# Down projection reworked to full-bank 512-column matmuls over an interleaved high/low weight tile, with two-step accumulation and a new bank plan for the last rows

A Trainium2 kernel in raw Bass, reviewed for correctness before it was run.

## The reference

~~~python
import numpy as np
import jax
import jax.numpy as jnp
def _softmax(x, axis=-1):
    return jax.nn.softmax(x, axis=axis)
def _gelu(x):
    return jax.nn.gelu(x, approximate=True)
def _silu(x):
    return jax.nn.silu(x)
def _sigmoid(x):
    return jax.nn.sigmoid(x)
def _layernorm(x, axis=-1, eps=1e-05):
    m = jnp.mean(x, axis=axis, keepdims=True)
    v = jnp.var(x, axis=axis, keepdims=True)
    return (x - m) / jnp.sqrt(v + eps)
def _scatter_add(tgt, idx, src, axis=0):
    return tgt.at[idx].add(src)
def _segment_sum(src, seg, n):
    return jax.ops.segment_sum(src, seg, n)
kernel_name = 'mk_xattn_ffn_d1_seqx_r4_c1189e'
def setup_inputs(seed: int=0):
    np.random.seed(seed)
    _w = jnp.asarray
    def _rec_inputs():
        import jax
        import jax.numpy as jnp
        _rk = jax.random.key(seed)
        x = -0.0003929 + 0.9999 * jax.random.normal(jax.random.fold_in(_rk, 1), (16, 112, 256), jnp.float32)
        _lenS = 112 - jax.random.randint(jax.random.fold_in(_rk, 7), (16,), 0, max(1, 112 // 4) + 1, jnp.int32)
        _lenS2 = 375 - jax.random.randint(jax.random.fold_in(_rk, 8), (16,), 0, max(1, 375 // 4) + 1, jnp.int32)
        _ctx_1024P = jax.random.normal(jax.random.fold_in(_rk, 11), (16, 16, 256), jnp.float32)
        _ctx_1024c = jax.random.dirichlet(jax.random.fold_in(_rk, 511), 0.3 * jnp.ones((16,), jnp.float32), (16, 375))
        _ctx_1024t = jnp.einsum('bsk,bkd->bsd', _ctx_1024c, _ctx_1024P)
        _ctx_1024t = _ctx_1024t * jax.lax.rsqrt(jnp.mean(jnp.square(_ctx_1024t)) + 1e-12) * 0.953939
        ctx_1024 = 2.81802e-05 + 1.00001 * (_ctx_1024t + 0.3 * jax.random.normal(jax.random.fold_in(_rk, 611), (16, 375, 256), jnp.float32))
        return (x, ctx_1024)
    x, ctx_1024 = _rec_inputs()
    def _L0_xattn_setup():
        import jax, jax.numpy as jnp
        import numpy as np
        DIM = 256
        B, TQ, TK = (8, 512, 512)
        key = jax.random.key(seed)
        ks = jax.random.split(key, 8)
        s = 1.0 / np.sqrt(DIM)
        return {'texto': jax.random.normal(ks[0], (B, TQ, DIM), dtype=jnp.float32), 'imagen': jax.random.normal(ks[1], (B, TK, DIM), dtype=jnp.float32), 'Wq': jax.random.normal(ks[2], (DIM, DIM), dtype=jnp.float32) * s, 'bq': jnp.zeros((DIM,), dtype=jnp.float32), 'Wk': jax.random.normal(ks[3], (DIM, DIM), dtype=jnp.float32) * s, 'bk': jnp.zeros((DIM,), dtype=jnp.float32), 'Wv': jax.random.normal(ks[4], (DIM, DIM), dtype=jnp.float32) * s, 'bv': jnp.zeros((DIM,), dtype=jnp.float32)}
    _L0_xattn_all = _L0_xattn_setup()
    _L0_xattn_in = {k: v for k, v in _L0_xattn_all.items() if k in ('Wq', 'bq', 'Wk', 'bk', 'Wv', 'bv')}
    del _L0_xattn_all
    def _L0_ffn_setup():
        import jax, jax.numpy as jnp
        import numpy as np
        B, S, H = (2, 256, 256)
        E, F = (8, 1024)
        GATE_TEMP = 0.1
        key = jax.random.key(seed)
        ks = jax.random.split(key, 6)
        s_h = 1.0 / np.sqrt(H)
        s_f = 1.0 / np.sqrt(F)
        return {'hidden_states': jax.random.normal(ks[0], (B, S, H), dtype=jnp.float32), 'w_router': jax.random.normal(ks[1], (H, E), dtype=jnp.float32) * s_h, 'w_gating': jax.random.normal(ks[2], (H, E), dtype=jnp.float32) * s_h, 'w_gate': jax.random.normal(ks[3], (E, H, F), dtype=jnp.float32) * s_h, 'w_up': jax.random.normal(ks[4], (E, H, F), dtype=jnp.float32) * s_h, 'w_down': jax.random.normal(ks[5], (E, F, H), dtype=jnp.float32) * s_f}
    _L0_ffn_all = _L0_ffn_setup()
    _L0_ffn_in = {k: v for k, v in _L0_ffn_all.items() if k in ('w_router', 'w_gating', 'w_gate', 'w_up', 'w_down')}
    del _L0_ffn_all
    return {'x': x, 'ctx_1024': ctx_1024, 'L0_xattn_Wq': _L0_xattn_in['Wq'], 'L0_xattn_bq': _L0_xattn_in['bq'], 'L0_xattn_Wk': _L0_xattn_in['Wk'], 'L0_xattn_bk': _L0_xattn_in['bk'], 'L0_xattn_Wv': _L0_xattn_in['Wv'], 'L0_xattn_bv': _L0_xattn_in['bv'], 'L0_ffn_w_router': _L0_ffn_in['w_router'], 'L0_ffn_w_gating': _L0_ffn_in['w_gating'], 'L0_ffn_w_gate': _L0_ffn_in['w_gate'], 'L0_ffn_w_up': _L0_ffn_in['w_up'], 'L0_ffn_w_down': _L0_ffn_in['w_down']}
def reference(x, ctx_1024, L0_xattn_Wq, L0_xattn_bq, L0_xattn_Wk, L0_xattn_bk, L0_xattn_Wv, L0_xattn_bv, L0_ffn_w_router, L0_ffn_w_gating, L0_ffn_w_gate, L0_ffn_w_up, L0_ffn_w_down):
    import jax
    import jax.numpy as jnp
    def _L0_xattn_ref(texto, imagen, Wq, bq, Wk, bk, Wv, bv):
        import jax, jax.numpy as jnp
        import numpy as np
        DIM = 256
        B, TQ, TK = (8, 512, 512)
        q = texto @ Wq + bq
        k = imagen @ Wk + bk
        v = imagen @ Wv + bv
        scale = 1.0 / jnp.sqrt(jnp.asarray(texto.shape[-1], dtype=q.dtype))
        scores = jnp.einsum('bqd,bkd->bqk', q, k) * scale
        attn = jax.nn.softmax(scores, axis=-1)
        return jnp.einsum('bqk,bkd->bqd', attn, v)
    def _L0_ffn_ref(hidden_states, w_router, w_gating, w_gate, w_up, w_down):
        import jax, jax.numpy as jnp
        import numpy as np
        B, S, H = (2, 256, 256)
        E, F = (8, 1024)
        GATE_TEMP = 0.1
        x = hidden_states
        router_probs = jax.nn.softmax(jnp.einsum('bsh,he->bse', x, w_router), axis=-1)
        gate_weights = jax.nn.softmax(jnp.einsum('bsh,he->bse', x, w_gating) / GATE_TEMP, axis=-1)
        g = jnp.einsum('bsh,ehf->ebsf', x, w_gate)
        u = jnp.einsum('bsh,ehf->ebsf', x, w_up)
        h = jax.nn.silu(g) * u
        expert_out = jnp.einsum('ebsf,efh->ebsh', h, w_down)
        cw = router_probs * gate_weights
        cw = cw / (jnp.sum(cw, axis=-1, keepdims=True) + 1e-09)
        out = jnp.einsum('ebsh,bse->bsh', expert_out, cw)
        return out
    x = x + _L0_xattn_ref(_layernorm(x, axis=-1), ctx_1024, L0_xattn_Wq, L0_xattn_bq, L0_xattn_Wk, L0_xattn_bk, L0_xattn_Wv, L0_xattn_bv)
    x = x + _L0_ffn_ref(_layernorm(x, axis=-1), L0_ffn_w_router, L0_ffn_w_gating, L0_ffn_w_gate, L0_ffn_w_up, L0_ffn_w_down)
    return x
_drawn_inputs = setup_inputs
def setup_inputs(seed=0):
    import zlib
    import numpy as np
    out = dict(_drawn_inputs(seed))
    spreads = {'L0_xattn_bq': (0.0, 0.312), 'L0_xattn_bk': (0.0, 0.8), 'L0_xattn_bv': (0.0, 0.1)}
    factors = {}
    for name, (base, spread) in spreads.items():
        noise = np.random.default_rng([zlib.crc32(name.encode()), seed]).standard_normal(out[name].shape)
        drawn = base * np.exp(spread * noise) if base else spread * noise
        out[name] = jnp.asarray(drawn.astype(out[name].dtype))
    for name, factor in factors.items():
        out[name] = (out[name] * factor).astype(out[name].dtype)
    return out
~~~

## The kernel before

This version passed the check below.

Parts that the change does not touch are left out, as marked.

~~~python
import concourse.bass as bass
from concourse import mybir
from contextlib import ExitStack
def xattn_ffn_kernel(nc, x, ctx, wq, bq, wk, bk, wv, bv, w_router, w_gating, w_gate, w_up, w_down, out):
    fp32, fp32r = mybir.dt.float32, mybir.dt.float32r
    ALU, ACT, AX = mybir.AluOpType, mybir.ActivationFunctionType, mybir.AxisListType
    B, TQ, D = x.shape
    TK = ctx.shape[1]
    E, _, F = w_gate.shape
    P = 128
    DK = D // P
    KT = 3
    KP = TK // KT
    SK = TK + TK % 2
    PAIRS = B // 2
    TP = 2 * TQ
    T = B * TQ
    CP = 2
    TC = T // (2 * CP)
    TH = 2 * TC
    RT = TH // P
    TILES = CP * RT
    HALVES = 2
    FT = F // HALVES // P
    FPAIRS = FT // 2
    SETS = E * HALVES
    GROUPS = SETS * CP
    QUADS = GROUPS * FPAIRS
    X2_BANK = 7
    PLAIN = CP * FPAIRS
    HSLOTS = 4
    SCALE = float(D) ** -0.5
    EPS = 1e-5
    TEMP = 0.1
    DMA = 16
    A11, A12, S4, A22, S1, S3, S2 = range(7)
    A21 = S4
    PLAIN_B = {(1, 2): 0, (1, 1): 1, (2, 2): 2, (2, 1): 3}
    PLAIN_A = {(1, 1): A11, (1, 2): A12, (2, 1): A21, (2, 2): A22}
    TILES_C = ((1, 1), (1, 2), (2, 1), (2, 2))
    B11, B22, B21, T1, T2, T3, T4 = range(7)
    PRODUCTS = {1: (A11, B11), 2: (A12, B21), 3: (S4, B22), 4: (A22, T4), 5: (S1, T1), 6: (S2, T2), 7: (S3, T3)}
    PROD = {p: i + 1 for i, p in enumerate((1, 6, 5, 2, 7, 4, 3))}
    U2_SUM, U3_SUM, C22_SUM, C21_SUM, C12_SUM = range(1, 6)
    HID11, HID22, HID21, HID12 = range(1, 5)
    x_v = x.rearrange("b q d -> q b d")
    out_v = out.rearrange("b q d -> (b q) d").rearrange("(i p) d -> p i d", p=P)
    ctx_v = ctx.rearrange("(n two) (p t) d -> n p two (t d)", two=2, t=KT)
    gate_v = w_gate.rearrange("e (k p) f -> e p k f", p=P)
    up_v = w_up.rearrange("e (k p) f -> e p k f", p=P)
    down_v = w_down.rearrange("e (h t p) d -> e h p t d", p=P, h=HALVES)
    x1_dram = nc.dram_tensor("x1_dram", (T, D), fp32).ap()
    x1_pairs = x1_dram.rearrange("(n b q) d -> n q b d", b=2, q=TQ)
    x1_tiles = x1_dram.rearrange("(i p) d -> p i d", p=P)
    es = ExitStack()
    with es:
        def sb(name, shape, dt=fp32):
            return es.enter_context(nc.sbuf_tensor(name, shape, dt))
        def sem(name):
            return es.enter_context(nc.semaphore(name))
        def at_least(engine, semaphore, count):
            if count > 0:
                engine.wait_ge(semaphore, count)
        ident = sb("ident", [P, P])
        b_raw = sb("b_raw", [P, 2, DK])
# ... lines 66 to 107 left out
        PLAIN_AT = [(c - 1, (r - 1) * TC) for r, c in TILES_C]
        CT, PT, CN = 2 * DK * SK, 2 * KT * TQ, 2 * KT * D
        sizes = [CT, CT] + [DK * TP] * 4 + [DK * D] * 2 + [CN, CN, PT, PT, CN, CN] + [DK * TP] * 2 + [DK * D] * 2
        starts = [sum(sizes[:i]) for i in range(len(sizes) + 1)]
        HS, WD = 2 * 2 * TH, 2 * FT * D
        arena = sb("arena", [P, max(starts[-1], HSLOTS * HS + WD)], fp32r)
        part = [arena[:, a:b] for a, b in zip(starts, starts[1:])]
        ct_hi, ct_lo = [v.rearrange("p (b k n) -> p b k n", b=2, k=DK) for v in part[0:2]]
        xt_hi, xt_lo, q_hi, q_lo, at_hi, at_lo = [v.rearrange("p (k t) -> p k t", k=DK) for v in part[2:6] + part[14:16]]
        bk_cols = part[14].rearrange("p (k s q) -> p k s q", k=DK, s=2)
        m_hi, m_lo, wv_hi, wv_lo = [v.rearrange("p (k n) -> p k n", k=DK) for v in part[6:8] + part[16:18]]
        pt_hi, pt_lo = [v[0:KP, :].rearrange("p (b t q) -> p b t q", b=2, t=KT) for v in part[10:12]]
        cn_hi, cn_lo = [[v[0:KP, :].rearrange("p (b t d) -> p b t d", b=2, t=KT) for v in (part[a], part[b])]
                        for a, b in ((8, 12), (9, 13))]
        hs = [arena[:, a:a + HS].rearrange("p (l j t) -> p l j t", l=2, j=2) for a in (0, HS, 2 * HS + WD, 3 * HS + WD)]
        wd = arena[:, 2 * HS:2 * HS + WD].rearrange("p (l t d) -> p l t d", l=2, t=FT)
        bn1 = sb("bn1", [TQ, B, 6])
        mv1 = sb("mv1", [TQ, B, 3])
        power_c = sb("power_c", [TQ, B])
        var1, rstd1, shift1, bias1 = (sb(n, [TQ, B]) for n in ("var1", "rstd1", "shift1", "bias1"))
        bn2 = sb("bn2", [TQ, 2, 2, 6])
        mv2 = sb("mv2", [TQ, 2, 2, 3])
        var2, rstd2, q_bk, neg_max, neg_top, mass, inv_mass = (
            sb(n, [TQ, 2, 2]) for n in ("var2", "rstd2", "q_bk", "neg_max", "neg_top", "mass", "inv_mass"))
        logits = sb("logits", [P, TILES, 2 * E])
        lg = sb("lg", [P, TILES * 2, E])
        lg_f = lg[:, :, :].rearrange("p i e -> p (i e)")
        lg_top = sb("lg_top", [P, TILES * 2])
# ... lines 136 to 139 left out
        ps = es.enter_context(nc.psum_tensor("ps", [P, 8, 512], fp32))
# ... lines 141 to 146 left out
        ps_at = ps[:, 6, 0:DK * TP].rearrange("p (k t) -> p k t", k=DK)
        ps_o = ps[0:TQ, 7, :].rearrange("p (b n) -> p b n", b=2)
        ps_x2 = ps[:, X2_BANK, 0:DK * TP].rearrange("p (k t) -> p k t", k=DK)
        ps_l = ps[:, X2_BANK, 0:RT * 2 * E].rearrange("p (i n) -> p i n", i=RT)
        ps_wt = [ps[:, 5 + i, :].rearrange("p (k n) -> p k n", k=DK) for i in range(2)]
        ps_idle = ps[0:TQ, 7, 0:TILES * 2 * E]
        ps_m = ps[:, 3, :].rearrange("p (k n) -> p k n", k=DK)
        ps_b = ps[:, 4, 0:2 * DK].rearrange("p (a two) -> p a two", two=2)
        ps_c0 = ps[0:TQ, 4, 2 * DK:2 * DK + 1]
        ps_plain = [ps[:, i, 0:TC] for i in range(3)]
        g_a, g_x, g_y = [ps[:, i, 0:TC] for i in range(3)]
        u_a, u_x, u_y = [ps[:, 3 + i, 0:TC] for i in range(3)]
        ps_r = [ps[:, 6 + i // 2 % 2, i % 2 * D:(i % 2 + 1) * D] for i in range(RT)]
        ps_end = ps_r[0:4] + [ps[:, i // 2, i % 2 * D:(i % 2 + 1) * D] for i in range(RT - 4)]
        x_parts = [sem(f"x_part{i}") for i in range(4)]
        weights_in, biases_in, router_in = [sem("wq_in"), sem("wk_in")], sem("biases_in"), sem("router_in")
        wv_in, bv_in = sem("wv_in"), sem("bv_in")
        zeros_set, consts_set, lg_cleared = sem("zeros_set"), sem("consts_set"), sem("lg_cleared")
        wt_ready, wt_hi_done, wt_lo_done = sem("wt_ready"), sem("wt_hi_done"), sem("wt_lo_done")
        m_ready, m_hi_done, m_lo_done = sem("m_ready"), sem("m_hi_done"), sem("m_lo_done")
        b_hi_done, b_split_done, b_ready, b_summed, qbias_done, c0_ready, c0_done = (
            sem(n) for n in ("b_hi_done", "b_split_done", "b_ready", "b_summed", "qbias_done", "c0_ready", "c0_done"))
        wv_hi_done, wv_lo_done = sem("wv_hi_done"), sem("wv_lo_done")
        xt_ready, ct_ready, q_ready = sem("xt_ready"), sem("ct_ready"), sem("q_ready")
        scores_ready, pt_ready, mix_ready = sem("scores_ready"), sem("pt_ready"), sem("mix_ready")
        at_ready, o_ready, x2t_ready, logits_ready = sem("at_ready"), sem("o_ready"), sem("x2t_ready"), sem("logits_ready")
# ... lines 173 to 182 left out
        CTX_ROWS = (slice(0, KP - KP % 16), slice(KP - KP % 16, KP))
        ctx_in = [[sem(f"ctx_in{s}{b}") for b in range(2)] for s in range(2)]
        sum13, sum24 = [[sem(f"{n}_{cp}") for cp in range(CP)] for n in ("sum13", "sum24")]
        s3_made, second7_hi, second7_lo = sem("s3_made"), sem("second7_hi"), sem("second7_lo")
        part_hi, part_lo = [{(cp, n): sem(f"{n}_{h}_{cp}") for cp in range(CP) for n in ("first", "second", "s13", "s2", "s4")}
                            for h in ("hi", "lo")]
        cw_step, lg_exp, cw_ready = sem("cw_step"), sem("lg_exp"), sem("cw_ready")
        w_in, t_step, w_hi_done, w_done = [sem("w_in0"), sem("w_in1")], [sem("t_step0"), sem("t_step1")], sem("w_hi_done"), sem("w_done")
        wd_in, wd_hi_done, wd_done = sem("wd_in"), sem("wd_hi_done"), sem("wd_done")
        gate_prod, up_prod, gate_p1, up_p1 = sem("gate_prod"), sem("up_prod"), sem("gate_p1"), sem("up_p1")
        gate_sum, up_sum = sem("gate_sum"), sem("up_sum")
        plain_ready = sem("plain_ready")
        act_done, hid_done, hid_hi_done, hid_lo_done = sem("act_done"), sem("hid_done"), sem("hid_hi_done"), sem("hid_lo_done")
        row_ready, acc_done, stored = sem("row_ready"), sem("acc_done"), sem("stored")
        PARTS = {"first": (A11, slice(0, 3, 2), 2), "second": (A21, slice(1, 4, 2), 2), "s13": (S1, slice(4, 6), 2),
                 "s2": (S2, slice(4, 5), 1), "s4": (S4, slice(5, 6), 1)}
        def split_of(cp, name, tile):
            at, src, n = PARTS[name]
            return tile[:, cp, at:at + n, :], s2_first if (cp, name) == (0, "s2") else xf[:, src, :]
        def raw_set(n):
            if n < 2 or n % 2:
                return w_raw0, w_in[0], 2 * DMA * ((n + 3) // 2)
            return w_raw1, w_in[1], 2 * DMA * (n // 2)
        def three(w_high, w_low, m_high, m_low):
            return [(w_high, m_high), (w_high, m_low), (w_low, m_high)]
        def accumulate(dst, passes, first=True, last=True, onto=False):
            for i, (w, m) in enumerate(passes):
                ins = nc.tensor.matmul(dst, w, m, start=first and i == 0, stop=last and i == len(passes) - 1, skip_group_check=onto)
            return ins
        def low(dst, src, high):
            return nc.vector.tensor_tensor(dst, src, high.bitcast(fp32), ALU.subtract)
        block = es.enter_context(nc.Block())
        @block.sync
        def _(sp):
# ... lines 217 to 233 left out
            def load_down(hn):
                at_least(sp, wd_done, hn)
                if hn == 0:
                    sp.wait_ge(pt_ready, 2 * PAIRS)
                    sp.wait_ge(q_bk_done, PAIRS)
                sp.dma_start(wd_raw, down_v[hn // HALVES, hn % HALVES]).then_inc(wd_in, DMA)
            def load_weights(i):
                sp.dma_start(wqk_raw[i], (wq, wk)[i].rearrange("(k p) n -> p k n", p=P)).then_inc(weights_in[i], DMA)
# ... lines 242 to 244 left out
            def load_biases():
                with nc.allow_non_contiguous_dma("a few short rows"):
                    for i, src in enumerate((bq, bk)):
                        sp.dma_start(b_raw[:, i, :], src.rearrange("(k p) -> p k", p=P)).then_inc(biases_in, DMA)
            def load_wv():
                sp.dma_start(wv_raw, wv.rearrange("(k p) n -> p k n", p=P)).then_inc(wv_in, DMA)
            def load_bv():
                sp.dma_start(bv_all, bv[None, :].broadcast_to((TQ, D))).then_inc(bv_in, DMA)
            def load_router():
                with nc.allow_non_contiguous_dma("a few short rows"):
                    for i, src in enumerate((w_router, w_gating)):
                        sp.dma_start(wr_raw[:, :, i * E:(i + 1) * E], src.rearrange("(k p) n -> p k n", p=P)).then_inc(router_in, DMA)
            load_x(0)
            load_weights(0)
# ... lines 259 to 298 left out
            sp.wait_ge(xn2_done, PAIRS)
            sp.dma_start(acc, x1_tiles).then_inc(acc_in, DMA)
            load_down(1)
            for hn in range(1, SETS):
                if hn + 1 < SETS:
                    load_set(2 * hn + 2)
                    load_set(2 * hn + 3)
                    load_down(hn + 1)
            sp.wait_ge(acc_done, RT * (GROUPS - 1))
            sp.dma_start(out_v[:, 0:RT, :], acc[:, 0:RT, :]).then_inc(stored, DMA)
            for a, b, count in ((4, 6, 2), (0, 2, 4), (2, 4, 6), (6, RT, RT)):
                sp.wait_ge(acc_done, RT * (GROUPS - 1) + count)
                sp.dma_start(out_v[:, RT + a:RT + b, :], acc[:, RT + a:RT + b, :]).then_inc(stored, DMA)
            sp.wait_ge(stored, 5 * DMA)
        @block.gpsimd
        def _(pool):
            def root1(i, rows):
                pool.wait_ge(stats1_done, i + 1)
                nc.gpsimd.tensor_tensor(rstd1[:, rows], var1[:, rows], power_c[:, rows], ALU.pow).then_inc(root1_done, 1)
                pool.wait_ge(root1_done, i + 1)
                nc.gpsimd.tensor_tensor(bias1[:, rows], shift1[:, rows], rstd1[:, rows], ALU.mult).then_inc(bias1_done, 1)
            def root2(p):
                pool.wait_ge(stats2_done, p + 1)
# ... lines 322 to 342 left out
            def low_part(cp, name):
                pool.wait_ge(part_hi[cp, name], 1)
                hi, src = split_of(cp, name, xc_hi)
                lo, _ = split_of(cp, name, xc_lo)
                nc.gpsimd.tensor_tensor(lo, src, hi.bitcast(fp32), ALU.subtract).then_inc(part_lo[cp, name], 1)
            def sum_s4():
                pool.wait_ge(sum13[0], 2)
# ... lines 350 to 854 left out
        def _(ve):
# ... lines 856 to 883 left out
            def query_bias():
                ve.wait_ge(b_ready, 1)
                nc.vector.tensor_reduce(vb_sum[:], ps_b, AX.X, ALU.add).then_inc(b_summed, 1)
                ve.wait_ge(b_summed, 1)
                for j in range(DK):
                    ins = nc.vector.tensor_scalar(qbias[:, j:j + 1], vb_sum[:, j:j + 1], -SCALE, None, ALU.mult)
                ins.then_inc(qbias_done, 1)
            def both_biases():
                ve.wait_ge(c0_ready, 1)
                nc.vector.tensor_scalar(c0[:], ps_c0, SCALE, None, ALU.mult).then_inc(c0_done, 1)
            def xt_low(p):
                ve.wait_ge(xt_hi_done, p + 1)
# ... lines 896 to 917 left out
            def neg_maximum(p, b):
                ve.wait_ge(scores_ready, 2 * p + b + 1)
                nc.vector.tensor_reduce(neg_max[:, p % 2, b:b + 1], ps_s[b][:, 0:TK], AX.X, ALU.min).then_inc(neg_max_done, 1)
            def shift(p, b):
                ve.wait_ge(q_bk_done, p + 1)
                ve.wait_ge(neg_max_done, 2 * p + b + 1)
                both = q_bk[:, p % 2, b:b + 1]
                nc.vector.tensor_scalar(neg_top[:, p % 2, b:b + 1], neg_max[:, p % 2, b:b + 1], both, both,
                                        ALU.subtract, ALU.add).then_inc(neg_top_done, 1)
            def pt_low(p, b):
                ve.wait_ge(pt_hi_done, 2 * p + b + 1)
# ... lines 929 to 936 left out
            def residual1(p):
                ve.wait_ge(o_ready, p + 1)
                ve.wait_ge(bv_added, p + 1)
                rows = xs[:, 2 * p:2 * p + 2, :]
                nc.vector.tensor_tensor(rows, rows, ps_o, ALU.add).then_inc(x1_done, 1)
            def stats2(p):
                at_least(ve, xn2_done, p - 1)
# ... lines 944 to 950 left out
                nc.vector.drain()
                nc.vector.tensor_reduce(var2[:, p % 2, :], mv2[:, p % 2, :, 1:3], AX.X, ALU.add).then_inc(stats2_done, 1)
            def sums_of_pair(p):
                ve.wait_ge(xf_done, p + 1)
# ... lines 955 to 959 left out
            def sums_1_3(cp):
                ve.wait_ge(xf_done, PAIRS // CP * (cp + 1))
                for name in ("s13", "s4"):
                    ve.wait_ge(part_lo[0, name], 1)
                nc.vector.tensor_tensor(xf[:, 4, :], xf[:, 1, :], xf[:, 3, :], ALU.add).then_inc(sum13[cp], 1)
                nc.vector.tensor_tensor(xf[:, 5, :], xf[:, 0, :], xf[:, 1, :], ALU.subtract).then_inc(sum13[cp], 1)
            def sums_2_4(cp):
# ... lines 967 to 973 left out
            def keep_logits(cp):
                ve.wait_ge(logits_ready, cp + 1)
                nc.vector.tensor_copy(logits[:, cp * RT:(cp + 1) * RT, :], ps_l).then_inc(logits_done, 1)
            def plain_hidden(n, i):
                ve.wait_ge(act_done, 4 * n + i + 1)
                ve.wait_ge(plain_ready, 8 * n + 2 * i + 2)
                nc.vector.tensor_tensor(plain_tile[i], plain_tile[i], ps_plain[(8 * n + 2 * i + 1) % 3], ALU.mult).then_inc(hid_done, 1)
            def gate_u2(n):
                ve.wait_ge(gate_p1, n - PLAIN + 1)
                ve.wait_ge(gate_prod, 7 * (n - PLAIN) + PROD[6])
                ve.wait_ge(hid_lo_done if n == PLAIN else hid_done, 4 * n)
                nc.vector.tensor_tensor(g12, g_x, g21, ALU.add).then_inc(gate_sum, 1)
            def gate_u3_c22(n):
                ve.wait_ge(gate_prod, 7 * (n - PLAIN) + PROD[7])
                nc.vector.tensor_tensor(g22, g_x, g21, ALU.add).then_inc(gate_sum, 1)
                ve.wait_ge(gate_sum, 5 * (n - PLAIN) + U3_SUM)
                nc.vector.tensor_tensor(g22, g_y, g22, ALU.add).then_inc(gate_sum, 1)
            def gate_c21_c12(n):
                ve.wait_ge(gate_prod, 7 * (n - PLAIN) + PROD[4])
                nc.vector.tensor_tensor(g21, g_x, g21, ALU.add).then_inc(gate_sum, 1)
                ve.wait_ge(gate_prod, 7 * (n - PLAIN) + PROD[3])
                nc.vector.tensor_tensor(g12, g_y, g12, ALU.add).then_inc(gate_sum, 1)
            def up_u2(n):
                ve.wait_ge(up_p1, n - PLAIN + 1)
                ve.wait_ge(up_prod, 7 * (n - PLAIN) + PROD[6])
# ... lines 999 to 1001 left out
                at_least(ve, hid_lo_done, 4 * (n - 1))
                nc.vector.tensor_tensor(u12[n % 2], u_x, u21[n % 2], ALU.add).then_inc(up_sum, 1)
            def up_u3_c22(n):
                ve.wait_ge(up_prod, 7 * (n - PLAIN) + PROD[7])
                at_least(ve, hid_lo_done, 4 * (n - 1) + HID22)
                nc.vector.tensor_tensor(u22, u_x, u21[n % 2], ALU.add).then_inc(up_sum, 1)
                ve.wait_ge(up_sum, 5 * (n - PLAIN) + U3_SUM)
                nc.vector.tensor_tensor(u22, u_y, u22, ALU.add).then_inc(up_sum, 1)
            def up_c21(n):
                ve.wait_ge(up_prod, 7 * (n - PLAIN) + PROD[4])
                nc.vector.tensor_tensor(u21[n % 2], u_x, u21[n % 2], ALU.add).then_inc(up_sum, 1)
            def up_c12(n):
                ve.wait_ge(up_prod, 7 * (n - PLAIN) + PROD[3])
                nc.vector.tensor_tensor(u12[n % 2], u_y, u12[n % 2], ALU.add).then_inc(up_sum, 1)
            def hidden11(n):
                ve.wait_ge(act_done, 4 * n + HID11)
                ve.wait_ge(up_prod, 7 * (n - PLAIN) + PROD[2])
                nc.vector.tensor_tensor(g11, g11, u_a, ALU.mult).then_inc(hid_done, 1)
            def hidden22(n):
                ve.wait_ge(act_done, 4 * n + HID22)
                ve.wait_ge(up_sum, 5 * (n - PLAIN) + C22_SUM)
                nc.vector.tensor_tensor(u22, g22, u22, ALU.mult).then_inc(hid_done, 1)
            def hidden21(n):
                ve.wait_ge(act_done, 4 * n + HID21)
                ve.wait_ge(up_sum, 5 * (n - PLAIN) + C21_SUM)
                nc.vector.tensor_tensor(u21[n % 2], g21, u21[n % 2], ALU.mult).then_inc(hid_done, 1)
            def hidden12(n):
                ve.wait_ge(act_done, 4 * n + HID12)
                ve.wait_ge(up_sum, 5 * (n - PLAIN) + C12_SUM)
                nc.vector.tensor_tensor(u12[n % 2], g12, u12[n % 2], ALU.mult).then_inc(hid_done, 1)
            def add_plain_rows(i):
                if i == 0:
                    ve.wait_ge(cw_ready, 1)
                    ve.wait_ge(acc_in, DMA)
                add_rows(0, i, ps_r[i])
            def add_rows(g, i, src, made=None):
                e = g // (HALVES * CP)
                tile = g % CP * RT + i
                ve.wait_ge(row_ready, RT * g + (made or min((i // 2 + 1) * 2, RT)))
                nc.vector.scalar_tensor_tensor(acc[:, tile, :], src, cw[:, tile, e:e + 1], acc[:, tile, :],
                                               ALU.mult, ALU.add).then_inc(acc_done, 1)
            def from_top():
                lv = logits[:, :, :].rearrange("p i (two e) -> p (i two) e", two=2)
                ve.wait_ge(logits_done, CP)
                nc.vector.tensor_reduce(lg_top[:], lv, AX.X, ALU.max).then_inc(cw_step, 1)
                ve.wait_ge(cw_step, 1)
                nc.vector.tensor_tensor(lg[:], lv, lg_top[:, :, None].broadcast_to((P, 2 * TILES, E)), ALU.subtract).then_inc(cw_step, 1)
            def shares():
                ve.wait_ge(lg_exp, 1)
                nc.vector.tensor_reduce(lg_sum[:], lg[:], AX.X, ALU.add).then_inc(cw_step, 1)
                ve.wait_ge(cw_step, 3)
                nc.vector.reciprocal(lg_top[:], lg_sum[:]).then_inc(cw_step, 1)
                ve.wait_ge(cw_step, 4)
                nc.vector.tensor_tensor(lg[:], lg[:], lg_top[:, :, None].broadcast_to((P, 2 * TILES, E)), ALU.mult).then_inc(cw_step, 1)
            def combine_weights():
                ve.wait_ge(cw_step, 5)
                lgv = lg[:, :, :].rearrange("p (i two) e -> p i two e", two=2)
                nc.vector.tensor_tensor(cw_raw[:], lgv[:, :, 0, :], lgv[:, :, 1, :], ALU.mult).then_inc(cw_step, 1)
                ve.wait_ge(cw_step, 6)
                nc.vector.tensor_reduce(cw_sum[:], cw_raw[:], AX.X, ALU.add).then_inc(cw_step, 1)
                ve.wait_ge(cw_step, 7)
                nc.vector.tensor_scalar(cw_sum[:], cw_sum[:], 1e-9, None, ALU.add).then_inc(cw_step, 1)
                ve.wait_ge(cw_step, 8)
                nc.vector.reciprocal(lg_sum[:, 0:TILES], cw_sum[:]).then_inc(cw_step, 1)
                ve.wait_ge(cw_step, 9)
                nc.vector.tensor_tensor(cw[:], cw_raw[:], lg_sum[:, 0:TILES, None].broadcast_to((P, TILES, E)), ALU.mult).then_inc(cw_ready, 1)
            nc.vector.memset(lg_f, 0.0).then_inc(lg_cleared, 1)
            stats1(0)
# ... lines 1070 to 1218 left out
            plain_hidden(2, 3)
            add_plain_rows(0)
            add_plain_rows(1)
            add_plain_rows(2)
            add_plain_rows(3)
            plain_hidden(3, 0)
            plain_hidden(3, 1)
            plain_hidden(3, 2)
            plain_hidden(3, 3)
            sums_1_3(1)
            def quad(n):
                g, odd = n // FPAIRS - 1, n % FPAIRS
                gate_u2(n)
                if odd:
                    add_rows(g, 0, ps_r[0])
                    add_rows(g, 1, ps_r[1])
                else:
                    add_rows(g - 1, 4, ps_r[4])
                    add_rows(g - 1, 5, ps_r[5])
                up_u2(n)
                gate_u3_c22(n)
                if odd:
                    add_rows(g, 2, ps_r[2])
                    add_rows(g, 3, ps_r[3])
                up_u3_c22(n)
                if not odd:
                    add_rows(g - 1, 6, ps_r[6])
                gate_c21_c12(n)
                hidden11(n)
                hidden22(n)
                up_c21(n)
                up_c12(n)
                hidden21(n)
                hidden12(n)
                if n == PLAIN:
                    sums_2_4(1)
            for n in range(PLAIN, QUADS):
                quad(n)
            for i in range(4, RT):
                add_rows(GROUPS - 2, i, ps_r[i])
            for i, made in ((4, 2), (5, 2), (0, 4), (1, 4), (2, 6), (3, 6), (6, RT)):
                add_rows(GROUPS - 1, i, ps_end[i], made)
        @block.tensor
        def _(pe):
            def transpose_weights(i):
                pe.wait_ge(consts_set, 1)
                pe.wait_ge(weights_in[i], DMA)
                for et in range(DK):
                    for k in range(DK):
                        ins = nc.tensor.transpose(ps_wt[i][:, et, k * P:(k + 1) * P], wqk_raw[i][:, k, et * P:(et + 1) * P], ident[:])
                ins.then_inc(wt_ready, 1)
            def merged_weights():
                pe.wait_ge(wt_lo_done, 2)
                for it in range(DK):
# ... lines 1273 to 1290 left out
            def both_biases():
                pe.wait_ge(qbias_done, 1)
                pe.wait_ge(b_hi_done, 1)
                accumulate(ps_c0, [(ones, bqk_prod[:, et:et + 1]) for et in range(DK)]).then_inc(c0_ready, 1)
            def transpose_norm(p):
                pe.wait_ge(xn_done, p + 1)
# ... lines 1297 to 1301 left out
            def transpose_ctx(p, b):
                pe.wait_ge(ctx_in[p % 2][b], len(CTX_ROWS) * DMA * (p // 2 + 1))
                at_least(pe, ct_lo_done, 2 * p + b)
                if b == 0:
# ... lines 1306 to 1365 left out
            def transpose_norm2(p):
                pe.wait_ge(xn2_done, p + 1)
                at_least(pe, xf_done, p)
                pe.wait_ge(x1_done, min(p + 2, PAIRS))
                if p in (3, 4):
                    pe.wait_ge(sum13[0], p - 2)
# ... lines 1372 to 1377 left out
            def route(cp, i):
                if i == 0:
                    pe.wait_ge(router_in, 2 * DMA)
                    pe.wait_ge(xf_done, PAIRS // CP * (cp + 1))
                    if cp == 0:
                        pe.wait_ge(sum13[0], 2)
# ... lines 1384 to 1393 left out
            def plain(n, m, i):
# ... lines 1395 to 1400 left out
                if h >= 3:
                    pe.wait_ge(hid_done if h % 2 == 0 else act_done, (h - 3) // 2 + 1)
                if m == 0 and i == 0:
                    pe.wait_ge(w_done, fp + 1)
                    pe.wait_ge(part_lo[cp, "first"], 1)
                r, c = TILES_C[i]
                if r == 2:
# ... lines 1408 to 1410 left out
                accumulate(ps_plain[h % 3], [t for k in (1, 2) for t in
                                             three(w_hi[:, fp, m, PLAIN_B[k, c], :], w_lo[:, fp, m, PLAIN_B[k, c], :],
                                                   xc_hi[:, cp, PLAIN_A[r, k], :], xc_lo[:, cp, PLAIN_A[r, k], :])]).then_inc(plain_ready, 1)
            def product(n, m, p, bank, first):
                cp, fp = n // FPAIRS % CP, n % FPAIRS
                a, b = PRODUCTS[p]
                return accumulate(bank, three(w_hi[:, fp, m, b, :], w_lo[:, fp, m, b, :], xc_hi[:, cp, a, :], xc_lo[:, cp, a, :]),
                                  first=first, onto=not first)
            def gate_1_6_5(n):
# ... lines 1420 to 1426 left out
                if n == PLAIN:
                    pe.wait_ge(act_done, 4 * n)
                    pe.wait_ge(hid_done, 4 * n)
                else:
                    pe.wait_ge(act_done, 4 * (n - 1) + HID11)
                product(n, 0, 1, g_a, True).then_inc(gate_prod, 1)
                at_least(pe, gate_sum, 5 * (n - PLAIN))
                product(n, 0, 6, g_x, True).then_inc(gate_prod, 1)
                product(n, 0, 5, g_y, True).then_inc(gate_prod, 1)
            def gate_2_7(n):
                pe.wait_ge(gate_p1, n - PLAIN + 1)
                product(n, 0, 2, g_a, False).then_inc(gate_prod, 1)
                pe.wait_ge(gate_sum, 5 * (n - PLAIN) + U2_SUM)
                product(n, 0, 7, g_x, False).then_inc(gate_prod, 1)
            def gate_4_3(n):
                pe.wait_ge(gate_sum, 5 * (n - PLAIN) + U3_SUM)
                product(n, 0, 4, g_x, False).then_inc(gate_prod, 1)
                pe.wait_ge(gate_sum, 5 * (n - PLAIN) + C22_SUM)
                product(n, 0, 3, g_y, False).then_inc(gate_prod, 1)
            def up_1_6_5(n):
                if n == PLAIN:
                    pe.wait_ge(pt_lo_done, 2 * PAIRS)
                    pe.wait_ge(mix_done, PAIRS)
                else:
                    pe.wait_ge(hid_done, 4 * (n - 1) + HID11)
                product(n, 1, 1, u_a, True).then_inc(up_prod, 1)
                at_least(pe, up_sum, 5 * (n - PLAIN))
                product(n, 1, 6, u_x, True).then_inc(up_prod, 1)
                product(n, 1, 5, u_y, True).then_inc(up_prod, 1)
            def up_2_7(n):
                pe.wait_ge(up_p1, n - PLAIN + 1)
                product(n, 1, 2, u_a, False).then_inc(up_prod, 1)
                pe.wait_ge(up_sum, 5 * (n - PLAIN) + U2_SUM)
                product(n, 1, 7, u_x, False).then_inc(up_prod, 1)
            def up_4_3(n):
                pe.wait_ge(up_sum, 5 * (n - PLAIN) + U3_SUM)
                product(n, 1, 4, u_x, False).then_inc(up_prod, 1)
                pe.wait_ge(up_sum, 5 * (n - PLAIN) + C22_SUM)
                product(n, 1, 3, u_y, False).then_inc(up_prod, 1)
            def row_passes(g, i, fp):
                h = hs[(FPAIRS * g + fp) % HSLOTS]
                toks = slice(i * P, (i + 1) * P)
                return [t for j in range(2) for t in three(h[:, 0, j, toks], h[:, 1, j, toks],
                                                           wd[:, 0, 2 * fp + 1 - j, :], wd[:, 1, 2 * fp + 1 - j, :])]
            def down(g, i):
                if i == 0:
                    pe.wait_ge(wd_done, g // CP + 1)
                    pe.wait_ge(hid_lo_done, 4 * FPAIRS * (g + 1))
                    if g == 0:
                        pe.wait_ge(at_lo_done, PAIRS)
                if g == 0 and i == 2:
                    pe.wait_ge(x1_done, PAIRS)
                    pe.wait_ge(second7_lo, 1)
                    pe.wait_ge(xf_done, PAIRS)
                    pe.wait_ge(logits_done, CP)
                if i % 2 == 0:
                    at_least(pe, acc_done, RT * g + i - 2 if i > 2 else RT * g - 1 if i == 0 else RT * g)
                accumulate(ps_r[i], [t for fp in range(FPAIRS) for t in row_passes(g, i, fp)]).then_inc(row_ready, 1)
            pe.wait_ge(lg_cleared, 1)
            transpose_weights(0)
            keep_busy(1)
            transpose_weights(1)
            keep_busy(1)
            transpose_norm(0)
            keep_busy(1)
            merged_weights()
            key_bias_row()
            transpose_ctx(0, 0)
            query_bias()
            queries(0)
# ... lines 1497 to 1635 left out
            plain(3, 0, 0)
            plain(3, 1, 0)
            plain(3, 0, 1)
            plain(3, 1, 1)
            plain(3, 0, 2)
            plain(3, 1, 2)
            plain(3, 0, 3)
            plain(3, 1, 3)
            down(0, 4)
            def quad(n):
                g = n // FPAIRS - 1
                gate_1_6_5(n)
                if n % FPAIRS:
                    down(g, 2)
                else:
                    down(g - 1, 5)
                up_1_6_5(n)
                if n % FPAIRS == 0:
                    down(g - 1, 6)
                gate_2_7(n)
                if n % FPAIRS:
                    down(g, 3)
                up_2_7(n)
                gate_4_3(n)
                if n % FPAIRS:
                    down(g, 4)
                up_4_3(n)
                if n % FPAIRS == 0:
                    down(g, 0)
                    down(g, 1)
            for n in range(PLAIN, QUADS):
                quad(n)
            down(GROUPS - 2, 5)
            down(GROUPS - 2, 6)
            g = GROUPS - 1
            last = 4 * (QUADS - 1)
            def last_rows(i, passes, first=False, last=False):
                return accumulate(ps_end[i], passes, first=first, last=last)
            def earlier(i):
                last_rows(i, row_passes(g, i, 0), first=i % 2 == 0)
            def later(i):
                last_rows(i, row_passes(g, i, 1), last=i % 2 == 1 or i == RT - 1).then_inc(row_ready, 1)
            pe.wait_ge(wd_done, SETS)
            pe.wait_ge(hid_lo_done, last)
            pe.wait_ge(act_done, last + HID11)
            pe.wait_ge(gate_sum, 5 * (QUADS - PLAIN))
            for i in range(4, RT):
                earlier(i)
            pe.wait_ge(hid_lo_done, 4 * QUADS)
            for i in (4, 5):
                later(i)
            for a in (0, 2):
                pe.wait_ge(acc_done, RT * g - 1 if a == 0 else RT * g)
                for i in (a, a + 1):
                    earlier(i)
                for i in (a, a + 1):
                    later(i)
            later(6)
_INS = ['x', 'ctx_1024', 'L0_xattn_Wq', 'L0_xattn_bq', 'L0_xattn_Wk', 'L0_xattn_bk', 'L0_xattn_Wv', 'L0_xattn_bv',
        'L0_ffn_w_router', 'L0_ffn_w_gating', 'L0_ffn_w_gate', 'L0_ffn_w_up', 'L0_ffn_w_down']
def kernel(**inputs):
    import numpy as _np
    import concourse.bacc as _bacc
    from concourse import mybir as _mybir
    from concourse.bass_utils import run_bass_kernel_spmd as _run
    nc = _bacc.Bacc("TRN2", target_bir_lowering=False, num_devices=1)
    arrays, args = {}, []
    for name in _INS:
        a = _np.ascontiguousarray(inputs[name])
        arrays[f"in_{name}"] = a
        args.append(nc.dram_tensor(f"in_{name}", a.shape, _mybir.dt.from_np(a.dtype), kind="ExternalInput").ap())
    shape = tuple(inputs['x'].shape)
    args.append(nc.dram_tensor("out_dram", shape, _mybir.dt.from_np(_np.dtype('float32')), kind="ExternalOutput").ap())
# ... lines 1709 to 1711 left out
~~~

## The change

The down projection used three 256-column passes per step (high×high, high×low, low×high). The change interleaves the high and low halves of the down weights so that one 512-column matmul does both passes that share the stationary hidden block, leaving one 256-column pass for the low hidden part. Each wide row tile then fills a whole PSUM bank, and VectorE adds the two column halves to `acc` in two steps ordered by the new `acc_half`. Row slots alternate between banks 6 and 7, and the last group spreads over banks freed by the gate and up products.

~~~diff
--- before.py
+++ after.py
@@ -40,8 +40,9 @@
     TILES_C = ((1, 1), (1, 2), (2, 1), (2, 2))
     B11, B22, B21, T1, T2, T3, T4 = range(7)
     PRODUCTS = {1: (A11, B11), 2: (A12, B21), 3: (S4, B22), 4: (A22, T4), 5: (S1, T1), 6: (S2, T2), 7: (S3, T3)}
     PROD = {p: i + 1 for i, p in enumerate((1, 6, 5, 2, 7, 4, 3))}
+    NARROW = 4
     U2_SUM, U3_SUM, C22_SUM, C21_SUM, C12_SUM = range(1, 6)
     HID11, HID22, HID21, HID12 = range(1, 5)
     x_v = x.rearrange("b q d -> q b d")
     out_v = out.rearrange("b q d -> (b q) d").rearrange("(i p) d -> p i d", p=P)
@@ -119,9 +120,10 @@
         pt_hi, pt_lo = [v[0:KP, :].rearrange("p (b t q) -> p b t q", b=2, t=KT) for v in part[10:12]]
         cn_hi, cn_lo = [[v[0:KP, :].rearrange("p (b t d) -> p b t d", b=2, t=KT) for v in (part[a], part[b])]
                         for a, b in ((8, 12), (9, 13))]
         hs = [arena[:, a:a + HS].rearrange("p (l j t) -> p l j t", l=2, j=2) for a in (0, HS, 2 * HS + WD, 3 * HS + WD)]
-        wd = arena[:, 2 * HS:2 * HS + WD].rearrange("p (l t d) -> p l t d", l=2, t=FT)
+        wd_wide = arena[:, 2 * HS:2 * HS + WD].rearrange("p (t n) -> p t n", t=FT)
+        wd = wd_wide.rearrange("p t (l d) -> p l t d", l=2)
         bn1 = sb("bn1", [TQ, B, 6])
         mv1 = sb("mv1", [TQ, B, 3])
         power_c = sb("power_c", [TQ, B])
         var1, rstd1, shift1, bias1 = (sb(n, [TQ, B]) for n in ("var1", "rstd1", "shift1", "bias1"))
@@ -155,10 +157,12 @@
         ps_c0 = ps[0:TQ, 4, 2 * DK:2 * DK + 1]
         ps_plain = [ps[:, i, 0:TC] for i in range(3)]
         g_a, g_x, g_y = [ps[:, i, 0:TC] for i in range(3)]
         u_a, u_x, u_y = [ps[:, 3 + i, 0:TC] for i in range(3)]
-        ps_r = [ps[:, 6 + i // 2 % 2, i % 2 * D:(i % 2 + 1) * D] for i in range(RT)]
-        ps_end = ps_r[0:4] + [ps[:, i // 2, i % 2 * D:(i % 2 + 1) * D] for i in range(RT - 4)]
+        ps_first = [ps[:, 6 + i // 2, i % 2 * D:(i % 2 + 1) * D] for i in range(NARROW)]
+        ps_rows = [ps[:, 6 + i, :] for i in range(2)]
+        ps_before = ps[:, 0, :]
+        ps_end = [ps[:, i, :] for i in (3, 4, 5, 6, 1, 2, 7)]
         x_parts = [sem(f"x_part{i}") for i in range(4)]
         weights_in, biases_in, router_in = [sem("wq_in"), sem("wk_in")], sem("biases_in"), sem("router_in")
         wv_in, bv_in = sem("wv_in"), sem("bv_in")
         zeros_set, consts_set, lg_cleared = sem("zeros_set"), sem("consts_set"), sem("lg_cleared")
@@ -192,9 +196,9 @@
         gate_prod, up_prod, gate_p1, up_p1 = sem("gate_prod"), sem("up_prod"), sem("gate_p1"), sem("up_p1")
         gate_sum, up_sum = sem("gate_sum"), sem("up_sum")
         plain_ready = sem("plain_ready")
         act_done, hid_done, hid_hi_done, hid_lo_done = sem("act_done"), sem("hid_done"), sem("hid_hi_done"), sem("hid_lo_done")
-        row_ready, acc_done, stored = sem("row_ready"), sem("acc_done"), sem("stored")
+        row_ready, acc_half, acc_done, stored = sem("row_ready"), sem("acc_half"), sem("acc_done"), sem("stored")
         PARTS = {"first": (A11, slice(0, 3, 2), 2), "second": (A21, slice(1, 4, 2), 2), "s13": (S1, slice(4, 6), 2),
                  "s2": (S2, slice(4, 5), 1), "s4": (S4, slice(5, 6), 1)}
         def split_of(cp, name, tile):
             at, src, n = PARTS[name]
@@ -1032,15 +1036,23 @@
             def add_plain_rows(i):
                 if i == 0:
                     ve.wait_ge(cw_ready, 1)
                     ve.wait_ge(acc_in, DMA)
-                add_rows(0, i, ps_r[i])
-            def add_rows(g, i, src, made=None):
-                e = g // (HALVES * CP)
-                tile = g % CP * RT + i
-                ve.wait_ge(row_ready, RT * g + (made or min((i // 2 + 1) * 2, RT)))
-                nc.vector.scalar_tensor_tensor(acc[:, tile, :], src, cw[:, tile, e:e + 1], acc[:, tile, :],
-                                               ALU.mult, ALU.add).then_inc(acc_done, 1)
+                ve.wait_ge(row_ready, (i // 2 + 1) * 2)
+                add(0, i, ps_first[i]).then_inc(acc_done, 1)
+            def add(g, i, src):
+                e, tile = g // (HALVES * CP), g % CP * RT + i
+                return nc.vector.scalar_tensor_tensor(acc[:, tile, :], src, cw[:, tile, e:e + 1], acc[:, tile, :], ALU.mult, ALU.add)
+            def add_half(g, i, src, made=None):
+                ve.wait_ge(row_ready, RT * g + (made or i + 1))
+                add(g, i, src[:, D:2 * D]).then_inc(acc_half, 1)
+            def add_rest(g, i, src, made=None):
+                ve.wait_ge(acc_half, RT * g + (made or i + 1) - NARROW)
+                add(g, i, src[:, 0:D]).then_inc(acc_done, 1)
+            def add_rows(g, i, src=None):
+                bank = ps_rows[(RT * g + i) % 2] if src is None else src
+                add_half(g, i, bank)
+                add_rest(g, i, bank)
             def from_top():
                 lv = logits[:, :, :].rearrange("p i (two e) -> p (i two) e", two=2)
                 ve.wait_ge(logits_done, CP)
                 nc.vector.tensor_reduce(lg_top[:], lv, AX.X, ALU.max).then_inc(cw_step, 1)
@@ -1227,23 +1239,26 @@
             plain_hidden(3, 3)
             sums_1_3(1)
             def quad(n):
                 g, odd = n // FPAIRS - 1, n % FPAIRS
+                if not odd:
+                    add_rows(g - 1, 4)
                 gate_u2(n)
                 if odd:
-                    add_rows(g, 0, ps_r[0])
-                    add_rows(g, 1, ps_r[1])
+                    for i in (0, 1):
+                        add_half(g, i, ps_rows[(RT * g + i) % 2])
+                    for i in (0, 1):
+                        add_rest(g, i, ps_rows[(RT * g + i) % 2])
+                up_u2(n)
+                if odd:
+                    add_rows(g, 2)
                 else:
-                    add_rows(g - 1, 4, ps_r[4])
-                    add_rows(g - 1, 5, ps_r[5])
-                up_u2(n)
+                    add_rows(g - 1, 5)
+                    add_rows(g - 1, 6)
                 gate_u3_c22(n)
                 if odd:
-                    add_rows(g, 2, ps_r[2])
-                    add_rows(g, 3, ps_r[3])
+                    add_rows(g, 3)
                 up_u3_c22(n)
-                if not odd:
-                    add_rows(g - 1, 6, ps_r[6])
                 gate_c21_c12(n)
                 hidden11(n)
                 hidden22(n)
                 up_c21(n)
@@ -1253,12 +1268,17 @@
                 if n == PLAIN:
                     sums_2_4(1)
             for n in range(PLAIN, QUADS):
                 quad(n)
-            for i in range(4, RT):
-                add_rows(GROUPS - 2, i, ps_r[i])
-            for i, made in ((4, 2), (5, 2), (0, 4), (1, 4), (2, 6), (3, 6), (6, RT)):
-                add_rows(GROUPS - 1, i, ps_end[i], made)
+            for i in (4, 5):
+                add_rows(GROUPS - 2, i)
+            add_rows(GROUPS - 2, 6, ps_before)
+            g = GROUPS - 1
+            for n, i in enumerate((4, 5, 0, 1, 2, 3)):
+                add_half(g, i, ps_end[i], n + 1)
+                add_rest(g, i, ps_end[i], n + 1)
+            ve.wait_ge(row_ready, RT * GROUPS)
+            add(g, RT - 1, ps_end[RT - 1][:, 0:D]).then_inc(acc_done, 1)
         @block.tensor
         def _(pe):
             def transpose_weights(i):
                 pe.wait_ge(consts_set, 1)
@@ -1467,8 +1487,20 @@
                 h = hs[(FPAIRS * g + fp) % HSLOTS]
                 toks = slice(i * P, (i + 1) * P)
                 return [t for j in range(2) for t in three(h[:, 0, j, toks], h[:, 1, j, toks],
                                                            wd[:, 0, 2 * fp + 1 - j, :], wd[:, 1, 2 * fp + 1 - j, :])]
+            def wide(dst, g, i, steps, first=True, last=True):
+                toks = slice(i * P, (i + 1) * P)
+                for n, (fp, j) in enumerate(steps):
+                    h, t = hs[(FPAIRS * g + fp) % HSLOTS], 2 * fp + 1 - j
+                    end = last and n == len(steps) - 1
+                    if end:
+                        nc.tensor.matmul(dst[:, 0:D], h[:, 1, j, toks], wd[:, 0, t, :], start=False, stop=False)
+                    ins = nc.tensor.matmul(dst, h[:, 0, j, toks], wd_wide[:, t, :], start=first and n == 0, stop=end)
+                    if not end:
+                        ins = nc.tensor.matmul(dst[:, 0:D], h[:, 1, j, toks], wd[:, 0, t, :], start=False, stop=False)
+                return ins
+            STEPS = [(fp, j) for fp in range(FPAIRS) for j in range(2)]
             def down(g, i):
                 if i == 0:
                     pe.wait_ge(wd_done, g // CP + 1)
                     pe.wait_ge(hid_lo_done, 4 * FPAIRS * (g + 1))
@@ -1478,11 +1510,17 @@
                     pe.wait_ge(x1_done, PAIRS)
                     pe.wait_ge(second7_lo, 1)
                     pe.wait_ge(xf_done, PAIRS)
                     pe.wait_ge(logits_done, CP)
-                if i % 2 == 0:
-                    at_least(pe, acc_done, RT * g + i - 2 if i > 2 else RT * g - 1 if i == 0 else RT * g)
-                accumulate(ps_r[i], [t for fp in range(FPAIRS) for t in row_passes(g, i, fp)]).then_inc(row_ready, 1)
+                r = RT * g + i
+                if r < NARROW:
+                    accumulate(ps_first[i], [t for fp in range(FPAIRS) for t in row_passes(g, i, fp)]).then_inc(row_ready, 1)
+                elif r == RT * (GROUPS - 1) - 1:
+                    pe.wait_ge(act_done, 4 * (QUADS - 1) + HID11)
+                    wide(ps_before, g, i, STEPS).then_inc(row_ready, 1)
+                else:
+                    pe.wait_ge(acc_done, 2 if r == NARROW else r - 1)
+                    wide(ps_rows[r % 2], g, i, STEPS).then_inc(row_ready, 1)
             pe.wait_ge(lg_cleared, 1)
             transpose_weights(0)
             keep_busy(1)
             transpose_weights(1)
@@ -1644,14 +1682,14 @@
             down(0, 4)
             def quad(n):
                 g = n // FPAIRS - 1
                 gate_1_6_5(n)
+                if n % FPAIRS == 0:
+                    down(g - 1, 5)
+                up_1_6_5(n)
                 if n % FPAIRS:
                     down(g, 2)
                 else:
-                    down(g - 1, 5)
-                up_1_6_5(n)
-                if n % FPAIRS == 0:
                     down(g - 1, 6)
                 gate_2_7(n)
                 if n % FPAIRS:
                     down(g, 3)
@@ -1668,30 +1706,27 @@
             down(GROUPS - 2, 5)
             down(GROUPS - 2, 6)
             g = GROUPS - 1
             last = 4 * (QUADS - 1)
-            def last_rows(i, passes, first=False, last=False):
-                return accumulate(ps_end[i], passes, first=first, last=last)
-            def earlier(i):
-                last_rows(i, row_passes(g, i, 0), first=i % 2 == 0)
-            def later(i):
-                last_rows(i, row_passes(g, i, 1), last=i % 2 == 1 or i == RT - 1).then_inc(row_ready, 1)
             pe.wait_ge(wd_done, SETS)
             pe.wait_ge(hid_lo_done, last)
-            pe.wait_ge(act_done, last + HID11)
             pe.wait_ge(gate_sum, 5 * (QUADS - PLAIN))
-            for i in range(4, RT):
-                earlier(i)
+            for i in (4, 5):
+                wide(ps_end[i], g, i, STEPS[0:2], last=False)
+            pe.wait_ge(hid_done, last + HID11)
+            wide(ps_end[0], g, 0, STEPS[0:2], last=False)
             pe.wait_ge(hid_lo_done, 4 * QUADS)
-            for i in (4, 5):
-                later(i)
-            for a in (0, 2):
-                pe.wait_ge(acc_done, RT * g - 1 if a == 0 else RT * g)
-                for i in (a, a + 1):
-                    earlier(i)
-                for i in (a, a + 1):
-                    later(i)
-            later(6)
+            for i in (4, 5, 0):
+                wide(ps_end[i], g, i, STEPS[2:4], first=False).then_inc(row_ready, 1)
+            pe.wait_ge(up_sum, 5 * (QUADS - PLAIN))
+            for i in (1, 2):
+                wide(ps_end[i], g, i, STEPS).then_inc(row_ready, 1)
+            for i, count in ((3, RT * g - 2), (6, RT * g - 1)):
+                pe.wait_ge(acc_done, count)
+                if i < RT - 1:
+                    wide(ps_end[i], g, i, STEPS).then_inc(row_ready, 1)
+                else:
+                    accumulate(ps_end[i][:, 0:D], [t for fp in range(FPAIRS) for t in row_passes(g, i, fp)]).then_inc(row_ready, 1)
 _INS = ['x', 'ctx_1024', 'L0_xattn_Wq', 'L0_xattn_bq', 'L0_xattn_Wk', 'L0_xattn_bk', 'L0_xattn_Wv', 'L0_xattn_bv',
         'L0_ffn_w_router', 'L0_ffn_w_gating', 'L0_ffn_w_gate', 'L0_ffn_w_up', 'L0_ffn_w_down']
 def kernel(**inputs):
     import numpy as _np
~~~

## The check

The check is the build for the chip, then a run in the instruction-level simulator with its race detector on. The run must end, and the outputs must be finite and agree with the reference within bounds. The ways it can end:

A. it passes
B. a data race: two accesses to the same memory (SBUF, PSUM or DRAM) that nothing orders, a PSUM bank conflict among them
C. a semaphore race: a wait that different increments can meet, or an increment or clear that is not ordered with a wait and can change what the wait sees
D. deadlock or hang: instructions wait on each other for ever, whether the build finds the cycle, the simulator stops, or the run times out
E. NaN or inf turns up in an output or on the way
F. wrong values: finite, but they differ from the reference by more than the check allows
G. a read of memory that was never written or still holds another tile's data, or an access out of bounds
H. the build refuses the kernel: no space, an operand or instruction that the hardware rules do not allow, or a check of the builder such as low-precision accumulation
I. the chip stops the program with an error

## The review, before the run

The sizes are RT=7, FPAIRS=2, GROUPS=32, QUADS=64, PLAIN=4 and D=256. Row r = 7g+i.

**Arithmetic.** `wd_wide[:, t, :]` is [hi 256 | lo 256], and `wd[:, 0, t, :]` is its first half. `wide` therefore puts h_hi·wd_hi + h_lo·wd_hi in columns 0:256 and h_hi·wd_lo in 256:512. `add_half` and `add_rest` sum both. These are the old `three` terms, with the same `2 * fp + 1 - j`. The last row (31,6) stays narrow, as do rows 0 to 3, and it gets one `add`.

**PSUM flags.** The first 512-column matmul carries start, so both halves are written and their bits set before the narrow matmul accumulates. The closing instruction is the wide one with stop, and it is also the returned one, so `row_ready` sits on the last matmul issued. The split calls (`STEPS[0:2], last=False`, then `STEPS[2:4], first=False`) leave one open group per bank, in banks 1, 2 and 3. The earlier version already wrote other columns of an open bank with start=False and passed. 512 fp32 columns is exactly one bank.

**Banks 6 and 7.**
- Row 4 (bank 6) waits `acc_done` 2, so rows 0 and 1 have been read.
- Row 5 (bank 7) waits 4, so rows 2 and 3 have been read.
- Any later r waits r-1, so row r-2, the previous user of that bank, is finished. `ps_rows[r % 2]` matches VectorE's `(RT * g + i) % 2`.

**Counts.**
- `acc_half` starts at row 4, so row r makes it r-3, which is `RT * g + i + 1 - NARROW`.
- `acc_done` is 4 from the plain rows, 213 rests (217 = RT·31), then 6, then 1, giving 224.
- The final order 4,5,0,1,2,3,6 matches the `made` values and the store counts 2, 4, 6 and 7.
- `acc_half` has only VectorE as producer, in order.

**`acc` read-modify-write.** `add_rest` waits for its own half. The same tile two groups later is ordered through PE: `acc_done` ≥ r-1 comes before `row_ready` r+1.

**Tail banks.**
- Row 216 goes to bank 0 after `act_done` 253, when ScalarE has read the last `g_a`. The old tail used the same condition.
- Banks 1 and 2 follow `gate_sum` 300. The visible readers of `g_x` and `g_y` are the five VectorE sums per quad.
- Bank 3 follows `hid_done` 253 (`hidden11` reads `u_a`). PE has already waited on `up_p1`.
- Banks 4 and 5 follow `up_sum` 300.
- Bank 6 follows `acc_done` 215 (row 214), and bank 7 follows 216 (row 215).

The early tail steps read hs slot 2, which holds quad 62. `hid_lo_done` 252 covers it.

**Deadlock.**
- Even quad: VectorE starts with row (g-1,4), which PE issued in the previous quad. Row 5 needs row 3 and row 6 needs row 4, both consumed by then. Both are issued before `gate_2_7`, so VectorE's adds after `up_u2` can proceed.
- Odd quad: rows 0 and 1 are issued at the end of the even quad. `down(g, 2)` needs rest 0, `down(g, 3)` needs rest 1, and `down(g, 4)` needs rest 2, which precedes `gate_u3_c22`. `up_1_6_5` now precedes `down(g, 2)` and depends only on the previous quad.
- Tail: rows 215 and 216 need row 213 and the last activation of `g_a`. Neither depends on a later row.

**hs and wd reuse.** `row_ready` still counts one per row, seven per group, in the same order, so unseen waits on it keep their meaning.

**Least trusted place.** `wd` lies at arena columns 7168–9216, over the attention parts cn_hi[0] (to 7360), cn_lo[0] (7360–8896) and pt_hi (from 8896). The old high half, 7168–8192, touched only cn. The new high block for t=3 is 8704–8960 and reaches into pt_hi, which pair 7's mix still reads. If the unseen first high split waited only for pair 6's mix, this would be a race. The old low half already overlapped pt_hi, so some wait on pair 7's mix had to exist. `load_down(0)` also starts only after `pt_ready` 16. A single wait guarding the whole `wd` before its high split is the natural form. The unseen writers must also index `wd` as p,l,t,d rather than flatten it.

VectorE takes one PSUM input per add, which the Trainium skill's PSUM page permits.

A 0.80, B 0.09, C 0.01, D 0.02, E 0.01, F 0.03, G 0.01, H 0.03, I 0.00
Forecast: A

## The result

The version passed the check. It also gave the right result on a Trainium2 chip.

## Which parts matter

Each of these was run through the same check:

- the change without its part at lines 1651 to 1693 (from `down(g - 1, 5)`) of the kernel before: was refused by the build ("AssertionError: matmul output free dimension mismatch: expected 256 (rhs free dimension), but got 512 /   line 1724, in _: earlier(i) /   line 1716, in earlier: last_rows(i, row_passes(g, i, 0), first=i % 2 == 0)")

## Why

The constants are RT = 7, FPAIRS = 2, GROUPS = 32, QUADS = 64, NARROW = 4 and D = 256. Row r is 7g + i. The reasons below come from reading the printed lines. The pass agrees with them but does not isolate each one, and every slip named is not run.

**Banks 6 and 7.** A wide row fills its bank, so the previous reader of that bank must be finished. PE waits `pe.wait_ge(acc_done, 2 if r == NARROW else r - 1)`. Four plain rows and one `add_rest` per wide row raise `acc_done`, so a count of r - 1 means row r - 2, the last user of the same bank, has been read whole. Row 4 needs only rows 0 and 1 in bank 6, hence 2. Waiting for r - 2 instead would let PE write a bank that VectorE may still be reading.

**Two adds into one `acc` tile.** `add_rest` waits `RT * g + (made or i + 1) - NARROW`, which is r - 3 where `made` is not given. Rows 4 to r have raised `acc_half` exactly r - 3 times. In the last group the rows come in another order, and `made` is the row's place in that order. Without `- NARROW`, the wait in row 4's `add_rest` would ask for 5 with the count at 1, and would stand before the next `add_half` in VectorE's program. Only later `add_half` instructions could raise the count, so VectorE would wait on itself.

**Accumulation flags.** Only the first wide matmul of a row carries start. The narrow ones use `start=False` on `dst[:, 0:D]`. The split tail resumes with `STEPS[2:4], first=False`, and its open groups lie in separate banks 1, 2 and 3. By the Trainium skill's PSUM page, a start clears the written-bits of the whole bank. A start on a narrow matmul would therefore make the next wide one overwrite columns 256:512, and `first=True` on the resumed part would drop the first half of the sum.

**Tail banks.**
- Row 216 goes to bank 0 after `act_done` 253, and VectorE reads it through `ps_before`. Had VectorE left out that argument, it would have read bank 6, which holds row 214.
- Banks 1 and 2 follow `gate_sum` 300.
- Bank 3 follows `hid_done` 253, since `hidden11` reads `u_a`.
- Banks 4 and 5 follow `up_sum` 300.
- Banks 6 and 7 follow `acc_done` 215 and 216, which cover rows 214 and 215.

**Progress.** In an even quad, rows 5 and 6 are issued before `gate_2_7`, and VectorE needs them only after `up_u2`. In an odd quad, `down(g, 4)` needs row 2, which VectorE adds before `gate_u3_c22`.

**What the run with a part left out decides.** With the old tail kept, the build stopped at `earlier(i)`: "expected 256 (rhs free dimension), but got 512". The widened `ps_end` banks and the new tail must therefore come together, and the builder checks the output width against the moving operand. The run says nothing about semaphores. The left-out part also held the removal of the old `down(g - 1, 5)`, `up_1_6_5(n)` and `if n % FPAIRS == 0:` lines in `quad`. The error's line 1724 is line 1683 of the kernel before, shifted by 41, where the diff up to `down(0, 4)` shifts by 38. So the three lines added above the old ones stayed in that version, and its `quad` issued `up_1_6_5` twice, and in even quads `down(g - 1, 5)` twice. The build stopped before that could matter, and the old order alone was not tried with the wide rows.

**Not settled.** The interleaved `wd` puts high block t = 3 at arena columns 8704–8960, over the start of `pt_hi` at 8896. The wait that orders this write after pair 7's mix is not printed. The pass under the race detector says the accesses were ordered there, not by which line. The writers of `wd` and `hs` are likewise not printed.

## On a chip

The version also gave the right result on a Trainium2 chip, so the wide float32r matmuls and the written-bit pattern hold there. By the Trainium skill's PSUM page, a bank collision depends on two engines overlapping in time, so the stronger assurance for other timings is the semaphore counts in the code. Nothing shown gives the number of chip runs or the speed.

## The review in hindsight

The forecast was right. The step that decided it was counting rows globally: "any later r waits r-1, so row r-2, the previous user of that bank, is finished", together with the check that VectorE's `(RT * g + i) % 2` picks the bank PE wrote. The count of `acc_half` as r - 3 closed the self-wait, and the bank-by-bank list closed the tail.

The place it trusted least, the interleaved `wd` over `pt_hi`, was well chosen. The arena offsets are correct, and the new high half does reach columns that the old high half did not. It closed that point by inference, "A single wait guarding the whole `wd` before its high split is the natural form", and left 0.09 on B. The pass supports the outcome, but which wait does the work remains unprinted.

No real flaw stands in the printed reasoning.

## What to carry to other kernels

When a result tile grows to a whole PSUM bank, recount every reuse wait by a global row number and check that writer and reader compute the same bank. Within each accumulation group that fills a bank, let only its first matmul carry start, since start clears the written-bits of the whole bank. When a tile's layout inside a shared arena is interleaved, recompute which older buffers each half now overlaps. Widening a destination also means converting every place that writes it: the run with the old tail kept was refused for 256 against 512 columns.
